# Magnitude bounds for the expert and down weights: squared sums on the scalar engine and a root on GPSIMD replace the vector engine's absolute-max reductions

A Trainium2 kernel in raw Bass, reviewed for correctness before it was run.

## The reference

~~~python
import numpy as np
import jax
import jax.numpy as jnp
def _softmax(x, axis=-1):
    return jax.nn.softmax(x, axis=axis)
def _gelu(x):
    return jax.nn.gelu(x, approximate=True)
def _silu(x):
    return jax.nn.silu(x)
def _sigmoid(x):
    return jax.nn.sigmoid(x)
def _layernorm(x, axis=-1, eps=1e-05):
    m = jnp.mean(x, axis=axis, keepdims=True)
    v = jnp.var(x, axis=axis, keepdims=True)
    return (x - m) / jnp.sqrt(v + eps)
def _scatter_add(tgt, idx, src, axis=0):
    return tgt.at[idx].add(src)
def _segment_sum(src, seg, n):
    return jax.ops.segment_sum(src, seg, n)
kernel_name = 'mk_flamingo_gated_d1_seqx_r2_745614'
def setup_inputs(seed: int=0):
    np.random.seed(seed)
    _w = jnp.asarray
    def _rec_inputs():
        import jax
        import jax.numpy as jnp
        _rk = jax.random.key(seed)
        x = -0.0002928 + 1 * jax.random.normal(jax.random.fold_in(_rk, 1), (2, 2048, 512), jnp.float32)
        _lenS = 2048 - jax.random.randint(jax.random.fold_in(_rk, 7), (2,), 0, max(1, 2048 // 4) + 1, jnp.int32)
        _lenS2 = 128 - jax.random.randint(jax.random.fold_in(_rk, 8), (2,), 0, max(1, 128 // 4) + 1, jnp.int32)
        _ctx_1024P = jax.random.normal(jax.random.fold_in(_rk, 11), (2, 16, 512), jnp.float32)
        _ctx_1024c = jax.random.dirichlet(jax.random.fold_in(_rk, 511), 0.3 * jnp.ones((16,), jnp.float32), (2, 128))
        _ctx_1024t = jnp.einsum('bsk,bkd->bsd', _ctx_1024c, _ctx_1024P)
        _ctx_1024t = _ctx_1024t * jax.lax.rsqrt(jnp.mean(jnp.square(_ctx_1024t)) + 1e-12) * 0.953939
        ctx_1024 = -1.39393e-06 + 0.999914 * (_ctx_1024t + 0.3 * jax.random.normal(jax.random.fold_in(_rk, 611), (2, 128, 512), jnp.float32))
        _validS = jnp.arange(2048)[None, :] < _lenS[:, None]
        _validS2 = jnp.arange(128)[None, :] < _lenS2[:, None]
        _causal = jnp.tril(jnp.ones((2048, 2048), dtype=bool))
        mask_Bx1x1xS2_ik0 = jnp.where(jnp.broadcast_to(_validS2[:, None, None, :], (2, 1, 1, 128)), 0, 1).astype(jnp.int32)
        mask_1x1xSxS2_ik0 = jnp.where(jnp.broadcast_to(_validS2[0:1, None, None, :], (1, 1, 2048, 128)), 0, 1).astype(jnp.int32)
        _g = jax.random.normal(jax.random.fold_in(_rk, 9001), (2, 1), jnp.float32)
        _g = jnp.sign(_g) * jnp.maximum(jnp.abs(_g), 1.0) + (_g == 0) * 1.0
        g_xattn = _g[0]
        g_ffn = _g[1]
        return (x, ctx_1024, mask_Bx1x1xS2_ik0, mask_1x1xSxS2_ik0, g_xattn, g_ffn)
    x, ctx_1024, mask_Bx1x1xS2_ik0, mask_1x1xSxS2_ik0, g_xattn, g_ffn = _rec_inputs()
    def _L0_xattn_setup():
        import jax, jax.numpy as jnp
        import numpy as np
        E, H = (512, 16)
        N, S, T = (2, 1024, 1024)
        key = jax.random.key(seed)
        ks = jax.random.split(key, 8)
        scale = 1.0 / np.sqrt(E)
        q = jax.random.normal(ks[0], (N, S, E), dtype=jnp.float32)
        k = jax.random.normal(ks[1], (N, T, E), dtype=jnp.float32)
        v = jax.random.normal(ks[2], (N, T, E), dtype=jnp.float32)
        pad_mask = jax.random.randint(ks[3], (N, 1, 1, T), 0, 2, dtype=jnp.int32)
        subsq_mask = jnp.tril(jnp.ones((S, T), dtype=jnp.int32))[None, None]
        Wq = jax.random.normal(ks[4], (E, E), dtype=jnp.float32) * scale
        Wk = jax.random.normal(ks[5], (E, E), dtype=jnp.float32) * scale
        Wv = jax.random.normal(ks[6], (E, E), dtype=jnp.float32) * scale
        bq = jnp.zeros((E,), dtype=jnp.float32)
        bk = jnp.zeros((E,), dtype=jnp.float32)
        bv = jnp.zeros((E,), dtype=jnp.float32)
        return {'query': q, 'key': k, 'value': v, 'pad_mask': pad_mask, 'subsq_mask': subsq_mask, 'Wq': Wq, 'bq': bq, 'Wk': Wk, 'bk': bk, 'Wv': Wv, 'bv': bv}
    _L0_xattn_all = _L0_xattn_setup()
    _L0_xattn_in = {k: v for k, v in _L0_xattn_all.items() if k in ('Wq', 'bq', 'Wk', 'bk', 'Wv', 'bv')}
    del _L0_xattn_all
    def _L0_ffn_setup():
        import jax, jax.numpy as jnp
        import numpy as np
        TOP_K = 2
        NUM_EXPERTS = 8
        key = jax.random.key(seed)
        ks = jax.random.split(key, 8)
        h, d, ds, E = (512, 256, 512, NUM_EXPERTS)
        s = 1.0 / np.sqrt(h)
        return {'x': jax.random.normal(ks[0], (2, 1024, h), jnp.float32), 'router': jax.random.normal(ks[1], (h, E), jnp.float32) * s, 'experts_gate': jax.random.normal(ks[2], (E, h, d), jnp.float32) * s, 'experts_up': jax.random.normal(ks[3], (E, h, d), jnp.float32) * s, 'experts_down': jax.random.normal(ks[4], (E, d, h), jnp.float32) * (1.0 / np.sqrt(d)), 'shared_gate': jax.random.normal(ks[5], (h, ds), jnp.float32) * s, 'shared_up': jax.random.normal(ks[6], (h, ds), jnp.float32) * s, 'shared_down': jax.random.normal(ks[7], (ds, h), jnp.float32) * (1.0 / np.sqrt(ds))}
    _L0_ffn_all = _L0_ffn_setup()
    _L0_ffn_in = {k: v for k, v in _L0_ffn_all.items() if k in ('router', 'experts_gate', 'experts_up', 'experts_down', 'shared_gate', 'shared_up', 'shared_down')}
    del _L0_ffn_all
    return {'x': x, 'ctx_1024': ctx_1024, 'mask_Bx1x1xS2_ik0': mask_Bx1x1xS2_ik0, 'mask_1x1xSxS2_ik0': mask_1x1xSxS2_ik0, 'g_xattn': g_xattn, 'g_ffn': g_ffn, 'L0_xattn_Wq': _L0_xattn_in['Wq'], 'L0_xattn_bq': _L0_xattn_in['bq'], 'L0_xattn_Wk': _L0_xattn_in['Wk'], 'L0_xattn_bk': _L0_xattn_in['bk'], 'L0_xattn_Wv': _L0_xattn_in['Wv'], 'L0_xattn_bv': _L0_xattn_in['bv'], 'L0_ffn_router': _L0_ffn_in['router'], 'L0_ffn_experts_gate': _L0_ffn_in['experts_gate'], 'L0_ffn_experts_up': _L0_ffn_in['experts_up'], 'L0_ffn_experts_down': _L0_ffn_in['experts_down'], 'L0_ffn_shared_gate': _L0_ffn_in['shared_gate'], 'L0_ffn_shared_up': _L0_ffn_in['shared_up'], 'L0_ffn_shared_down': _L0_ffn_in['shared_down']}
def reference(x, ctx_1024, mask_Bx1x1xS2_ik0, mask_1x1xSxS2_ik0, g_xattn, g_ffn, L0_xattn_Wq, L0_xattn_bq, L0_xattn_Wk, L0_xattn_bk, L0_xattn_Wv, L0_xattn_bv, L0_ffn_router, L0_ffn_experts_gate, L0_ffn_experts_up, L0_ffn_experts_down, L0_ffn_shared_gate, L0_ffn_shared_up, L0_ffn_shared_down):
    import jax
    import jax.numpy as jnp
    def _L0_xattn_ref(query, key, value, pad_mask, subsq_mask, Wq, bq, Wk, bk, Wv, bv):
        import jax, jax.numpy as jnp
        import numpy as np
        E, H = (512, 16)
        N, S, T = (2, 1024, 1024)
        n, s, e = query.shape
        t = value.shape[1]
        d = e // H
        q = (query @ Wq.T + bq).reshape(n, s, H, d).transpose(0, 2, 1, 3)
        k = (key @ Wk.T + bk).reshape(n, t, H, d).transpose(0, 2, 1, 3)
        v = (value @ Wv.T + bv).reshape(n, t, H, d).transpose(0, 2, 1, 3)
        att = jnp.einsum('bhsd,bhtd->bhst', q, k) / jnp.sqrt(jnp.float32(d))
        att = jnp.where(pad_mask == 0, jnp.float32(-1000000000.0), att)
        att = jnp.where(subsq_mask == 0, jnp.float32(-1000000000.0), att)
        prob = jax.nn.softmax(att, axis=-1)
        out = jnp.einsum('bhst,bhtd->bhsd', prob, v)
        return out.transpose(0, 2, 1, 3).reshape(n, s, e)
    def _L0_ffn_ref(x, router, experts_gate, experts_up, experts_down, shared_gate, shared_up, shared_down):
        import jax, jax.numpy as jnp
        import numpy as np
        TOP_K = 2
        NUM_EXPERTS = 8
        b, s, h = x.shape
        E = router.shape[1]
        shared_act = jax.nn.silu(jnp.einsum('bsh,hd->bsd', x, shared_gate))
        shared_up_out = jnp.einsum('bsh,hd->bsd', x, shared_up)
        shared_out = jnp.einsum('bsd,dh->bsh', shared_act * shared_up_out, shared_down)
        router_probs = jax.nn.softmax(jnp.einsum('bsh,he->bse', x, router), axis=-1)
        topk_probs, topk_idx = jax.lax.top_k(router_probs, TOP_K)
        coef = jnp.sum(jax.nn.one_hot(topk_idx, E, dtype=x.dtype) * topk_probs[..., None], axis=2)
        coef = coef.reshape(b * s, E)
        x_flat = x.reshape(b * s, h)
        gate = jnp.einsum('th,ehd->etd', x_flat, experts_gate)
        up = jnp.einsum('th,ehd->etd', x_flat, experts_up)
        expert_out = jnp.einsum('etd,edh->eth', jax.nn.silu(gate) * up, experts_down)
        routed = jnp.einsum('eth,te->th', expert_out, coef)
        return routed.reshape(b, s, h) + shared_out
    x = x + jnp.tanh(g_xattn[0]) * _L0_xattn_ref(_layernorm(x, axis=-1), ctx_1024, ctx_1024, mask_Bx1x1xS2_ik0, mask_1x1xSxS2_ik0, L0_xattn_Wq, L0_xattn_bq, L0_xattn_Wk, L0_xattn_bk, L0_xattn_Wv, L0_xattn_bv)
    x = x + jnp.tanh(g_ffn[0]) * _L0_ffn_ref(_layernorm(x, axis=-1), L0_ffn_router, L0_ffn_experts_gate, L0_ffn_experts_up, L0_ffn_experts_down, L0_ffn_shared_gate, L0_ffn_shared_up, L0_ffn_shared_down)
    return x
_drawn_inputs = setup_inputs
def setup_inputs(seed=0):
    import zlib
    import numpy as np
    out = dict(_drawn_inputs(seed))
    spreads = {'L0_xattn_bq': (0.0, 0.1), 'L0_xattn_bk': (0.0, 0.1), 'L0_xattn_bv': (0.0, 0.1)}
    factors = {}
    for name, (base, spread) in spreads.items():
        noise = np.random.default_rng([zlib.crc32(name.encode()), seed]).standard_normal(out[name].shape)
        drawn = base * np.exp(spread * noise) if base else spread * noise
        out[name] = jnp.asarray(drawn.astype(out[name].dtype))
    for name, factor in factors.items():
        out[name] = (out[name] * factor).astype(out[name].dtype)
    return out
~~~

## The kernel before

This version passed the check below.

Parts that the change does not touch are left out, as marked.

~~~python
from contextlib import ExitStack
import concourse.bass as bass
import numpy as np
from concourse import mybir
F32, F16 = mybir.dt.float32, mybir.dt.float16
I32, U32 = mybir.dt.int32, mybir.dt.uint32
ALU = mybir.AluOpType
ACT = mybir.ActivationFunctionType
AX = mybir.AxisListType
P = 128
B, S, E = 2, 2048, 512
T = 128
H, D = 16, 32
NX, DX, DS, TOP = 8, 256, 512, 2
TOK = B * S
NT = TOK // P
EC = E // P
HG = H // EC
REGION = TOK
SLOTS = TOK * TOP // P + NX - 1
LISTS = (NX + 1) * REGION
EPS = 1e-5
MASKED = -1e30
LOWEST = -3e38
X_SCALE = 1024.0
W_TOP = 16384.0
H_TOP = 16384.0
TINY = 2.0 ** -100
SMALL = 2.0 ** -40
LO_UP = 2048.0
EXPONENT = 0x7F800000
def build(nc, x, ctx_t, pad, sub, gates, wq_t, wk_t, wv_t, bq, bk, bv, router, w_gu, w_down, s_gu, s_down, out):
# ... lines 33 to 35 left out
    HALF = NT // B
    x1_dram = nc.dram_tensor("x1_rows", [TOK, E], F32).ap()
    xn_dram = nc.dram_tensor("normed_rows", [TOK, E], F32).ap()
    xt_dram = nc.dram_tensor("normed_transposed", [HALF, P, 2 * E], F16).ap()
    list_dram = nc.dram_tensor("token_of_row", [LISTS, 1], I32).ap()
    y_dram = nc.dram_tensor("expert_rows", [SLOTS * P, E], F32).ap()
    with ExitStack() as ctx:
        def sb(name, shape, dt=F32):
            return ctx.enter_context(nc.sbuf_tensor(name, shape, dt))
        def sems(names):
            return [ctx.enter_context(nc.semaphore(n)) for n in names.split()]
        bank = [ctx.enter_context(nc.psum_tensor(f"bank{i}", [P, 512], F32)) for i in range(8)]
        SPREAD_COLS = 24
        CH = 2048
        XD = DX // P * E
        SD = DS // P * E
        EXPERT_CHUNKS, DOWN_CHUNKS = NX * EC * 2 * DX // CH, NX * XD // CH
        SHARED_AT = (EXPERT_CHUNKS + 1) * 2 * CH
        SDOWN_AT = SHARED_AT + 4 * CH
        weights = sb("weights", [P, (SDOWN_AT + 3 * SD) // 2])
        gu = weights[:, :].bitcast(F16)
        def slot(i):
            return weights[:, i * CH:(i + 1) * CH]
        def raw(i):
            return weights[:, bass.ds((i + 1) * CH, CH)]
        def halves(i):
# ... lines 62 to 64 left out
        swd = gu[:, SDOWN_AT:SDOWN_AT + 3 * SD].rearrange("p (a n) -> p a n", a=3)
        wq_raw, sd_raw = slot(EXPERT_CHUNKS), slot(2)
        ident = sb("ident", [P, P])
        ident16 = sb("ident16", [P, P], F16)
        before = sb("before", [P, P], F16)
        ones = sb("ones", [P, P], F16)
        pad_raw = sb("pad_raw", [P, B, T], I32)
        pad_bias = sb("pad_bias", [P, B, T])
        pad_keep = sb("pad_keep", [P, B, T])
        gate_raw = sb("gate_raw", [P, 2])
        gate = sb("gate", [P, 2])
        bq_s = sb("bq_s", [P, EC])
        bk_s = sb("bk_s", [P, EC])
        router_s = sb("router_s", [P, EC, NX])
        router_w = sb("router_w", [P, 2, EC, NX], F16)
        half_power = sb("half_power", [P, 1])
        peak = sb("peak", [P, P])
        peak_all = sb("peak_all", [P, SPREAD_COLS])
        peak_top = sb("peak_top", [P, 1])
        peak_diag = sb("peak_diag", [P, P])
        ones_f = sb("ones_f", [P, P])
        w_scale = sb("w_scale", [P, 6])
        w_back = sb("w_back", [P, 6])
        h_scale = sb("h_scale", [P, 1])
        half_back = sb("half_back", [P, 1])
        f_back = sb("f_back", [P, 1])
        expert_no = sb("expert_no", [P, NX])
        region_at = sb("region_at", [P, NX])
        token_no = sb("token_no", [P, HALF, B], I32)
# ... lines 94 to 103 left out
        ARENA = 23 * 1024
# ... lines 105 to 118 left out
        DOWN_END = (DOWN_CHUNKS + 1) * CH
# ... lines 120 to 128 left out
        MIXED_END = top[0]
# ... lines 130 to 154 left out
        LAST_LISTS = 8
# ... lines 156 to 169 left out
        def down_raw(i):
            if i in (0, 3):
                return slot(EXPERT_CHUNKS)
            at = {1: DOWN_CHUNKS, 2: DOWN_CHUNKS - 1}[i] * CH
            return arena[:, at:at + CH]
        def down_halves(i):
# ... lines 176 to 201 left out
        f_y = [[[row_at(4 * u + 2 * b + k) for k in range(TOP)] for b in range(B)] for u in range(2)]
        f_out = [[row_at(8 + 2 * u + b) for b in range(B)] for u in range(2)]
        small_in, kv_in, v_in, wq_in = sems("small_in kv_in v_in wq_in")
        shared_in, sdown_in, down_peak_in = sems("shared_in0 shared_in1"), *sems("sdown_in down_peak_in")
        expert_in, down_in = sems("expert_in0 expert_in1 expert_in2"), sems("down_in0 down_in1 down_in2 down_in3")
        x_here, res_here, xn2_out, x1_out, rows_out = (
            sems(f"{n}0 {n}1") for n in ("x_here", "res_here", "xn2_out", "x1_out", "rows_out"))
        x2t_out, s_x1_here, s_base_out, sp_passed = sems("x2t_out s_x1_here s_base_out sp_passed")
        sub_here, list_zero = sems("sub_here list_zero")
        id_here, xg_here = (sems(f"{n}0 {n}1 {n}2 {n}3") for n in ("id_here", "xg_here"))
        y_out = sems("y_out0 y_out1")
        f_x_here, f_x1_here, f_y_here, f_out_done = (sems(f"{n}0 {n}1") for n in ("f_x_here", "f_x1_here", "f_y_here", "f_out_done"))
        dve_passed, pool_passed, peak_step, peak_read = sems("dve_passed pool_passed peak_step peak_read")
        const_set, pool_set, peak_set, peak_moved, diag_ready, scale_set, prep_hi, prep_lo, kv_mm, kv_set, gate_set, router_hi, router_lo = sems(
            "const_set pool_set peak_set peak_moved diag_ready scale_set prep_hi prep_lo kv_mm kv_set gate_set router_hi router_lo")
        ln1_stats, ln1_mv, ln1_eps, ln1_std, ln1_norm, xn_ready = sems("ln1_stats ln1_mv ln1_eps ln1_std ln1_norm xn_ready")
        xt_done, hi_ready, lo_ready, q_done, q_ready = sems("xt_done hi_ready lo_ready q_done q_ready")
        sub_set, mask_half, mask_set = sems("sub_set mask_half mask_set")
        s_done, max_done, shift_done, exp_done, pt_done, pt_ready, av_done, neg_done = sems(
            "s_done max_done shift_done exp_done pt_done pt_ready av_done neg_done")
        inv_done, attn_done = sems("inv_done0 inv_done1"), sems("attn_done0 attn_done1")
        x1_ready, ln2_stats, ln2_mv, ln2_eps, ln2_std, xn2_ready = sems(
            "x1_ready ln2_stats ln2_mv ln2_eps ln2_std xn2_ready")
        x2t_done, x2t_hi_ready, x2t_ready, logits_done, logit_max, logit_shift, r_exp_done, r_inv_done, r_top_done = sems(
            "x2t_done x2t_hi_ready x2t_ready logits_done logit_max logit_shift r_exp_done r_inv_done r_top_done")
        r_idx_done, first_done, chosen_done, rank_done, at_row_done, row_f_done, row_ready, tok_ready, seen_done, seen_zero = sems(
            "r_idx_done first_done chosen_done rank_done at_row_done row_f_done row_ready tok_ready seen_done seen_zero")
        pass1_over, counts_done, scale_step, plan_step, plan_ready = sems(
            "pass1_over counts_done scale_step plan_step plan_ready")
        gt_done, g_hi_ready, g_lo_ready, gu_done, g_act_ready, g_h_ready, g_top_done, g_size_done, g_scale_done, g_h_hi_done, g_h_lo_done, g_ht_done, g_ht_ready, gd_done, g_y_ready = sems(
            "gt_done g_hi_ready g_lo_ready gu_done g_act_ready g_h_ready g_top_done g_size_done g_scale_done g_h_hi_done g_h_lo_done g_ht_done g_ht_ready gd_done g_y_ready")
        s_t_done, s_base_done = sems("s_t_done s_base_done")
        f_idx_ready, fu_done, f_act_ready, f_h_ready, f_h_hi_done, f_h_lo_done, fd_done, f_c0_done, f_c1_done, f_c2_done, f_out_ready = sems(
            "f_idx_ready fu_done f_act_ready f_h_ready f_h_hi_done f_h_lo_done fd_done f_c0_done f_c1_done f_c2_done f_out_ready")
        def tile(J, v, lag, deep=2, span=2):
            return span * J + (v - lag), span // deep * J + (v - lag) // deep, (v - lag) % deep
        def live(n, total):
            return not isinstance(n, int) or 0 <= n < total
        def need(eng, sem, value):
            if not isinstance(value, int) or value > 0:
                eng.wait_ge(sem, value)
        def hold(eng, passed_by, *waits):
            for sem, value in waits:
                need(eng, sem, value)
            if not all(isinstance(value, int) for _, value in waits):
                eng.sem_inc(passed_by, 1)
        def pipeline(eng, body, total, lag, span=2, beside=None, inside=None, head=0, start=0):
# ... lines 249 to 263 left out
        RANK_AT = 64
        K_BANK = 2
        P_BANK, A_BANK, G_BANK, U_BANK = 4, 5, 6, 7
        LQ, LS = 2, 3
        LV, LX1, LX2, LR, LK = LS + 1, LS + 2, LS + 3, LS + 4, LS + 5
        LU, LG, LD, LB = LX2 + 1, LX2 + 2, LX2 + 3, LX2 + 4
        LAG2, LAG3, SPAN2 = 4, 4, 4
        HEAD1, SPAN1 = 16, 2
        FIRST = HALF
        SPLIT_J = HEAD1 // 2
        SPREAD_IT = HEAD1 - 1
        SPREAD_AT = 256
        PEAK_BANK = {1: G_BANK, 2: U_BANK, 3: P_BANK}
        SHARED_IT = 3
        LAST = LV
        N27, N28, N29, N30, N31 = range(NT - 5, NT)
        J27, J29, J31 = N27 // 2, N29 // 2, N31 // 2
        RANK_BANK = {N28: 1, N29: P_BANK, N30: P_BANK, N31: P_BANK}
        LOGIT_BANK = {N29: 1, N30: 1, N31: A_BANK}
        TURN_BANK = {N30: 2, N31: 3}
        UP_BANK, GATE_BANK, DOWN_BANK = {J29: U_BANK, J31: 2}, {J29: G_BANK, J31: 3}, {J27: G_BANK, J29: G_BANK, J31: P_BANK}
        DOWN_PEAKS = {5: (0, 1), 6: (2,), 7: (3,)}
        EXPERT_PEAKS = {8: (6,), 9: (7, 2), 10: (3,), 11: (4,), 12: (5,), 13: (0,), 14: (1,)}
        EXPERT_IT = 13
        SHARED_HI, SDOWN_HI, SMALL_HI, EXPERT_HI, DOWN_HI = 1, 3, 4, 5, 5 + EXPERT_CHUNKS
        SHARED_LO, SDOWN_LO, EXPERT_LO, DOWN_LO = 1, 3, 4, 4 + EXPERT_CHUNKS
        ALL_HI, ALL_LO = DOWN_HI + DOWN_CHUNKS, DOWN_LO + DOWN_CHUNKS
        def expert_group(i):
            return 0 if i >= 6 else 1 if i >= 2 else 2
        def list_at(n, u):
# ... lines 294 to 307 left out
        def _(sp):
# ... lines 309 to 352 left out
            def beside(it):
                if it == 1:
                    sp.dma_start(wv_s, wv_t).then_inc(v_in, 16)
                if it == NT:
                    sp.wait_ge(prep_lo, EXPERT_LO + EXPERT_CHUNKS)
                    load_down(0)
            def store_x1(n):
# ... lines 360 to 369 left out
            load_down(2)
            sp.wait_ge(prep_lo, DOWN_LO + 1)
            load_down(3)
            store_xn(N30)
# ... lines 374 to 412 left out
                    body3((it - SLOTS) // 2, (it - SLOTS) % 2)
            pipeline(sp, body2, SLOTS, LAG2, SPAN2, beside=beside2)
            pipeline(sp, body3, HALF, LAG3, start=LAG2)
        @block.gpsimd
        def _(pool):
            g = nc.gpsimd
            g.memset(ident[:, :], 0.0).then_inc(pool_set, 1)
            g.memset(ones[:, :], 1.0).then_inc(pool_set, 1)
            g.memset(half_power[:, :], -0.5).then_inc(pool_set, 1)
            g.memset(zeros_i[:, :], 0).then_inc(pool_set, 1)
            g.memset(seen[:, :], 0.0).then_inc(seen_zero, 1)
            g.memset(ones_f[:, :], 1.0).then_inc(pool_set, 1)
            g.memset(peak[:, :], 0.0).then_inc(pool_set, 1)
            pool.wait_ge(pool_set, 6)
            pool.dma_start(list_dram.rearrange("(p n) a -> p (n a)", p=P), zeros_i[:, :]).then_inc(list_zero, 16)
            g.affine_select(out=ident[:, :], in_=ident[:, :], compare_op=ALU.not_equal, fill=1.0, base=0,
                            pattern=[[-1, P]], channel_multiplier=1).then_inc(const_set, 1)
            g.affine_select(out=before[:, :], in_=ones[:, :], compare_op=ALU.is_gt, fill=0.0, base=0,
                            pattern=[[1, P]], channel_multiplier=-1).then_inc(const_set, 1)
            g.iota(expert_no[:, :], [[1, NX]], base=0, channel_multiplier=0, allow_small_or_imprecise_dtypes=True).then_inc(const_set, 1)
            g.iota(region_at[:, :], [[REGION, NX]], base=0, channel_multiplier=0, allow_small_or_imprecise_dtypes=True).then_inc(const_set, 1)
            g.iota(token_no[:, :, :], [[P, HALF], [S, B]], base=0, channel_multiplier=1).then_inc(const_set, 1)
            g.iota(step_at[:, :], [[P, NT]], base=0, channel_multiplier=0, allow_small_or_imprecise_dtypes=True).then_inc(const_set, 1)
            g.iota(slot_no[:, :], [[1, SLOTS]], base=0, channel_multiplier=0, allow_small_or_imprecise_dtypes=True).then_inc(const_set, 1)
            g.iota(upto_e[:, :, :], [[1, NX], [-1, NX]], base=0, channel_multiplier=0, allow_small_or_imprecise_dtypes=True).then_inc(const_set, 1)
            pool.wait_ge(small_in, 96)
            pool.wait_ge(const_set, 8)
            g.tensor_scalar(upto_e[:, :, :], upto_e[:, :, :], 0.0, None, ALU.is_ge).then_inc(const_set, 1)
            g.tensor_scalar(pad_bias[:, :, :], pad_raw[:, :, :], 0.0, MASKED, ALU.is_equal, ALU.mult).then_inc(const_set, 1)
            pool.wait_ge(const_set, 10)
            g.tensor_scalar(pad_keep[:, :, :], pad_bias[:, :, :], 0.0, None, ALU.is_equal).then_inc(const_set, 1)
            pool.wait_ge(const_set, 11)
            pool.wait_ge(list_zero, 16)
            def rows_of(n, j, u):
                at = list_at(n, u)
                if at == u:
                    need(pool, rows_out[u], 16 * TOP * j)
                g.tensor_copy(tok_i[at], token_no[:, :, :].rearrange("p j b -> p (j b)")[:, bass.ds(n, 1)]).then_inc(tok_ready, 1)
                hold(pool, pool_passed, (tok_ready, n + 1), (row_ready, n + 1))
                for k in range(TOP):
                    g.indirect_dma_start(list_dram, bass.IndirectOffsetOnAxis(ap=row_i[at][:, k:k + 1], axis=0),
                                         tok_i[at], None).then_inc(rows_out[u], 16)
            def second_norm(n, u):
                hold(pool, pool_passed, (ln2_mv, n + 1))
                g.tensor_scalar(norm2[u][:, 0:1], mv2[u][:, 1:2], EPS, None, ALU.add).then_inc(ln2_eps, 1)
                pool.wait_ge(ln2_eps, n + 1)
                g.tensor_tensor(norm2[u][:, 1:2], norm2[u][:, 0:1], half_power[:, :], ALU.pow).then_inc(ln2_std, 1)
            def body(J, v):
                def shift(k):
                    n, j, u = tile(J, v, LS)
                    if live(n, NT):
                        pool.wait_ge(max_done, group(n, k))
                        sc = score[u].rearrange("p (h t) -> p h t", h=H)[:, k * HG:(k + 1) * HG, :]
                        mx = peaks_of[u][:, k * HG:(k + 1) * HG].unsqueeze(2).to_broadcast([P, HG, T])
# ... lines 467 to 469 left out
                if live(n, NT):
                    if u == 0:
                        hold(pool, pool_passed, (sub_here, 16 * (j + 1)))
                        g.tensor_scalar(sub_bias, sub_raw, 0.0, MASKED, ALU.is_equal, ALU.mult).then_inc(sub_set, 1)
                    pool.wait_ge(sub_set, j + 1)
                    need(pool, max_done, group(n - 2, EC - 1))
                    g.tensor_tensor(mask_bias[u], sub_bias, pad_keep[:, u, :], ALU.mult).then_inc(mask_half, 1)
                shift(1)
                if live(n, NT):
                    pool.wait_ge(mask_half, n + 1)
                    g.tensor_tensor(mask_bias[u], mask_bias[u], pad_bias[:, u, :], ALU.add).then_inc(mask_set, 1)
                shift(2)
                n, j, u = tile(J, v, LX1)
                if live(n, NT):
                    second_norm(n, u)
                n, j, u = tile(J, v, 0)
                if live(n, NT):
                    hold(pool, pool_passed, (ln1_mv, n + 1))
                    g.tensor_scalar(norm[u][:, 0:1], mv[u][:, 1:2], EPS, None, ALU.add).then_inc(ln1_eps, 1)
                    pool.wait_ge(ln1_eps, n + 1)
                    g.tensor_tensor(norm[u][:, 1:2], norm[u][:, 0:1], half_power[:, :], ALU.pow).then_inc(ln1_std, 1)
                    hold(pool, pool_passed, (ln1_std, n + 1))
                    g.tensor_scalar(norm[u][:, 2:3], mv[u][:, 0:1], norm[u][:, 1:2], -1.0, ALU.mult, ALU.mult).then_inc(ln1_norm, 1)
                n, j, u = tile(J, v, LK)
                if live(n, NT):
                    rows_of(n, j, u)
            pipeline(pool, body, NT, LAST, head=HEAD1)
            second_norm(N31, 1)
            for n in (N28, N29, N30, N31):
                rows_of(n, n // 2, n % 2)
            g.drain().then_inc(pass1_over, 1)
            pool.wait_ge(pass1_over, 5)
            def body2(J, v):
                s, j, u = tile(J, v, 0, 4, SPAN2)
                if live(s, SLOTS):
                    hold(pool, pool_passed, (gt_done, s - 3), (id_here[u], 16 * (j + 1)))
                    g.indirect_dma_start(xg[u], None, xn_dram, bass.IndirectOffsetOnAxis(ap=id_in[u], axis=0)).then_inc(xg_here[u], 16)
            def body3(J, v):
                n, j, u = tile(J, v, 1)
                if live(n, HALF):
                    need(pool, f_y_here[u], 16 * B * TOP * j)
                    g.tensor_copy(f_idx[u], row_all[:, bass.ds(n * (B * TOP), B * TOP)]).then_inc(f_idx_ready, 1)
                    hold(pool, pool_passed, (f_idx_ready, n + 1), (f_out_ready, B * (n - 1)))
                    for b in range(B):
                        for k in range(TOP):
# ... lines 515 to 517 left out
            def beside2(it):
                if it == SLOTS + 1:
                    for u in range(2):
                        pool.wait_ge(y_out[u], 16 * ((SLOTS + 1 - u) // 2))
                if it >= SLOTS:
                    body3((it - SLOTS) // 2, (it - SLOTS) % 2)
            pipeline(pool, body2, SLOTS, LAG2, SPAN2, beside=beside2)
            pipeline(pool, body3, HALF, LAG3, start=LAG2)
        @block.scalar
        def _(act):
# ... lines 528 to 536 left out
            def body(J, v):
# ... lines 538 to 549 left out
                n, j, u = tile(J, v, LD)
                if live(n, NT) and u == 1:
                    act.wait_ge(f_h_ready, j + 1)
                    need(act, fd_done, j)
# ... lines 554 to 571 left out
                if live(n, NT):
                    act.wait_ge(logit_shift, n + 1)
                    need(act, r_idx_done, n)
                    a.activation(r_exp, bank[1][:, 0:NX], ACT.Exp, scale=w_back[:, 4:5], bias=logit_neg, accum_out=r_sum).then_inc(r_exp_done, 1)
                if isinstance(J, int):
                    midway(SPAN1 * J + v)
                elif v == 0:
                    split_high(J)
# ... lines 580 to 582 left out
                if live(n, NT):
                    act.wait_ge(x2t_done, n + 1)
                    need(act, logits_done, n - 1)
                    if u == 0:
                        need(act, x2t_out, 16 * j)
                    else:
                        need(act, fu_done, j)
                    a.activation(x2t[u][:, 0:E], bank[1][:, :], ACT.Copy, scale=X_SCALE).then_inc(x2t_hi_ready, 1)
                take_probs(3)
                n, j, u = tile(J, v, LG)
                if live(n, NT) and u == 1:
                    act.wait_ge(fu_done, j + 1)
                    need(act, f_h_lo_done, j)
# ... lines 596 to 612 left out
            def load_expert(i):
                act.dma_start(raw(i), expert_src(i)).then_inc(expert_in[expert_group(i)], 16)
            def beside(it):
                if it == 0:
                    for i in range(2):
                        act.dma_start(slot(i), shared_src(i)).then_inc(shared_in[i], 16)
                    act.dma_start(sd_raw, s_down_flat).then_inc(sdown_in, 16)
                if it == 1:
                    for i in range(DOWN_CHUNKS):
                        act.dma_start(slot(3 + i), down_src(i)).then_inc(down_peak_in, 16)
                if it == 3:
                    act.wait_ge(prep_lo, 1)
                    for i in (6, 7):
                        load_expert(i)
                if it == SHARED_IT + 2:
                    act.wait_ge(scale_set, 3)
                    a.activation(shared_halves(0)[0], slot(0), ACT.Copy, scale=w_scale[:, 5:6]).then_inc(prep_hi, 1)
                if it == 7:
                    act.wait_ge(peak_step, 3 + DOWN_CHUNKS)
                    for i in range(2, 6):
                        load_expert(i)
                if it == 9:
                    act.wait_ge(prep_lo, SDOWN_LO + 1)
                    for i in range(2):
                        load_expert(i)
                if it == SPREAD_IT:
                    act.wait_ge(scale_set, 6)
            def midway(it):
                if it == SHARED_IT + 3:
                    a.activation(shared_halves(1)[0], slot(1), ACT.Copy, scale=w_scale[:, 5:6]).then_inc(prep_hi, 1)
                if it == SHARED_IT + 4:
                    act.wait_ge(scale_set, 4)
                    a.activation(swd[:, 0, :], sd_raw, ACT.Copy, scale=w_scale[:, 3:4]).then_inc(prep_hi, 1)
                if it == SHARED_IT + 5:
                    act.wait_ge(prep_hi, SDOWN_HI + 1)
                    a.activation(swd[:, 2, :], swd[:, 0, :], ACT.Copy, scale=1.0 / LO_UP).then_inc(prep_hi, 1)
            def down_high(i):
                act.wait_ge(prep_lo, DOWN_LO + (3 if i == 3 else 0))
                act.wait_ge(down_in[i], 16)
                a.activation(down_halves(i)[0], by_expert(down_raw(i)), ACT.Copy, scale=w_scale[:, 2:3]).then_inc(prep_hi, 1)
            def split_high(J):
                i = J - SPLIT_J
                act.wait_ge(prep_lo, EXPERT_LO + i)
                a.activation(halves(i)[0], raw(i), ACT.Copy, scale=w_scale[:, 1:2]).then_inc(prep_hi, 1)
            def router_exp(n):
                act.wait_ge(logit_shift, n + 1)
                act.wait_ge(r_idx_done, n)
                a.activation(r_exp, bank[LOGIT_BANK[n]][:, 0:NX], ACT.Exp, scale=w_back[:, 4:5], bias=logit_neg, accum_out=r_sum).then_inc(r_exp_done, 1)
            def shared_tanh(j):
                act.wait_ge(fu_done, j + 1)
# ... lines 663 to 731 left out
                    shared_high(J31)
                if it == 1:
                    down_high(3)
                if it >= SLOTS:
                    body3((it - SLOTS) // 2, (it - SLOTS) % 2)
            pipeline(act, body2, SLOTS, LAG2, SPAN2, beside=beside2)
            pipeline(act, body3, HALF, LAG3, start=LAG2)
            for u in range(2):
                act.wait_ge(f_out_done[u], 16 * B * (HALF // 2))
        @block.vector
        def _(dve):
            d = nc.vector
            dve.wait_ge(pool_set, 6)
            d.memset(vaug[:, :, :, D:D + 1], 1.0)
            dve.wait_ge(wq_in, 16)
            d.tensor_reduce(peak[:, 0:1], wq_raw, AX.X, ALU.max, apply_absolute_value=True)
            dve.wait_ge(small_in, 96)
            d.tensor_reduce(peak[:, 19:20], router_s[:, :, :].rearrange("p c n -> p (c n)"), AX.X, ALU.max, apply_absolute_value=True).then_inc(peak_set, 1)
            scales, scaled = [0], [0]
            def top_peaks(k):
                dve.wait_ge(peak_moved, 2 * k - 1)
                d.tensor_reduce(peak_top[:, :], bank[PEAK_BANK[k]][:, 0:P], AX.X, ALU.max).then_inc(scale_step, 1)
                scales[0] += 1
                dve.wait_ge(scale_step, scales[0])
                d.tensor_scalar(peak_diag[:, :], ident[:, :], peak_top[:, :], None, ALU.mult).then_inc(diag_ready, 1)
            def all_peaks(k):
                dve.wait_ge(peak_moved, 2 * k)
                d.tensor_copy(peak_all[:, :], bank[PEAK_BANK[k]][:, SPREAD_AT:SPREAD_AT + SPREAD_COLS]).then_inc(peak_read, 1)
                dve.wait_ge(peak_read, k)
            def scale_of(i, col, least=TINY):
                d.tensor_scalar(w_back[:, i:i + 1], peak_all[:, col:col + 1], least, None, ALU.max).then_inc(scale_step, 1)
# ... lines 763 to 770 left out
                dve.wait_ge(scale_step, scales[0])
                back = 1.0 / W_TOP if i in (2, 3) else 1.0 / (W_TOP * X_SCALE)
                d.tensor_scalar(w_back[:, i:i + 1], w_back[:, i:i + 1], back, None, ALU.mult)
                d.tensor_scalar(w_scale[:, i:i + 1], w_scale[:, i:i + 1], W_TOP, None, ALU.mult).then_inc(scale_set, 1)
# ... lines 775 to 780 left out
            def query_weights():
                dve.wait_ge(router_hi, 1)
                d.scalar_tensor_tensor(router_w[:, 1], router_s[:, :, :], w_scale[:, 4:5], router_w[:, 0], ALU.mult, ALU.subtract).then_inc(router_lo, 1)
                dve.wait_ge(prep_hi, 1)
                d.scalar_tensor_tensor(wq[:, 1, :], wq_raw, w_scale[:, 0:1], wq[:, 0, :], ALU.mult, ALU.subtract).then_inc(prep_lo, 1)
            def keys_and_values():
                dve.wait_ge(small_in, 96)
# ... lines 788 to 933 left out
            peaks_taken = [0]
            def largest(col, w):
                peaks_taken[0] += 1
                d.tensor_reduce(peak[:, col:col + 1], w, AX.X, ALU.max, apply_absolute_value=True).then_inc(peak_step, 1)
            def whole_peaks(*ranges):
                dve.wait_ge(peak_step, peaks_taken[0])
                for col, a, b in ranges:
                    last = d.tensor_reduce(peak[:, col:col + 1], peak[:, a:b], AX.X, ALU.max)
                last.then_inc(peak_set, 1)
            def shared_low(i):
                dve.wait_ge(prep_hi, SHARED_HI + i + 1)
                hi, lo = shared_halves(i)
                d.scalar_tensor_tensor(lo, slot(i), w_scale[:, 5:6], hi, ALU.mult, ALU.subtract).then_inc(prep_lo, 1)
            def down_low(i):
                hi, lo = down_halves(i)
                dve.wait_ge(prep_hi, DOWN_HI + i + 1)
                d.scalar_tensor_tensor(lo, by_expert(down_raw(i)), w_scale[:, 2:3], hi, ALU.mult, ALU.subtract).then_inc(prep_lo, 1)
            def beside(it):
                if it == 0:
                    query_weights()
                if it == 1:
                    dve.wait_ge(shared_in[0], 16)
                    largest(1, slot(0))
                if it == 2:
                    keys_and_values()
                if it == SHARED_IT + 1:
                    top_peaks(2)
                if it == SHARED_IT + 2:
# ... lines 962 to 968 left out
                    link(d.tensor_scalar(f_back[:, :], f_back[:, :], gate[:, 1:2], None, ALU.mult))
                if it == EXPERT_IT + 2:
                    scale_of(1, 16, SMALL)
                    scale_of(2, 17)
            def midway(it):
                if it == SHARED_IT:
                    dve.wait_ge(shared_in[1], 16)
                    largest(2, slot(1))
                if it == SHARED_IT + 1:
                    dve.wait_ge(sdown_in, 16)
                    largest(3, sd_raw)
                    whole_peaks((21, 1, 3))
                if it == SHARED_IT + 3:
                    shared_low(0)
                if it == SHARED_IT + 4:
                    shared_low(1)
                if it == SHARED_IT + 5:
                    dve.wait_ge(prep_hi, SDOWN_HI + 1)
                    d.scalar_tensor_tensor(swd[:, 1, :], sd_raw, w_scale[:, 3:4], swd[:, 0, :], ALU.mult, ALU.subtract).then_inc(prep_lo, 1)
                for i in DOWN_PEAKS.get(it, ()):
                    dve.wait_ge(down_peak_in, 16 * DOWN_CHUNKS)
                    largest(4 + i, slot(3 + i))
                for i in EXPERT_PEAKS.get(it, ()):
                    dve.wait_ge(expert_in[expert_group(i)], 64 if expert_group(i) == 1 else 32)
                    largest(8 + i, raw(i))
                if it == EXPERT_IT + 1:
                    whole_peaks((16, 8, 8 + EXPERT_CHUNKS), (17, 4, 4 + DOWN_CHUNKS))
            def split_low(J):
                i = J - SPLIT_J
                hi, lo = halves(i)
                dve.wait_ge(prep_hi, EXPERT_HI + i + 1)
                d.scalar_tensor_tensor(lo, raw(i), w_scale[:, 1:2], hi, ALU.mult, ALU.subtract).then_inc(prep_lo, 1)
            steps = [0]
            def link(ins):
                steps[0] += 1
                ins.then_inc(plan_step, 1)
                dve.wait_ge(plan_step, steps[0])
            def plan():
                dve.wait_ge(counts_done, 1)
# ... lines 1008 to 1206 left out
        def _(pe):
            t = nc.tensor
            def transposes(dst, src, count):
                for c in range(count):
                    last = t.transpose(dst[:, c * P:(c + 1) * P], src[:, c * P:(c + 1) * P],
                                       (ident16 if src.dtype == F16 else ident)[:, :])
                return last
            def split_product(dst, hi, lo, w_hi, w_lo, chunks=EC):
                for c in range(chunks):
                    rows = slice(c * P, (c + 1) * P)
                    t.matmul(dst, hi[:, rows], w_hi(c), start=(c == 0), stop=False)
                    t.matmul(dst, hi[:, rows], w_lo(c), start=False, stop=False)
                    last = t.matmul(dst, lo[:, rows], w_hi(c), start=False, stop=(c == chunks - 1))
                return last
            def turn_peaks(k):
                pe.wait_ge(peak_set, k)
                t.transpose(bank[PEAK_BANK[k]][:, 0:P], peak[:, :], ident[:, :]).then_inc(peak_moved, 1)
            def spread_peaks(k):
                pe.wait_ge(diag_ready, k)
                t.matmul(bank[PEAK_BANK[k]][:, SPREAD_AT:SPREAD_AT + SPREAD_COLS], ones_f[:, :], peak_diag[:, 0:SPREAD_COLS],
                         start=True, stop=True).then_inc(peak_moved, 1)
            pe.wait_ge(const_set, 1)
            pe.wait_ge(pool_set, 6)
            turn_peaks(1)
            spread_peaks(1)
            pe.wait_ge(kv_in, 32)
            for co in range(EC):
                for ci in range(EC):
                    last = t.matmul(bank[K_BANK + co][:, 0:B * T], wk_s[:, ci, co * P:(co + 1) * P], ctx_s[:, ci, :],
                                    start=(ci == 0), stop=(ci == EC - 1))
            last.then_inc(kv_mm, 1)
            def values():
                pe.wait_ge(v_in, 16)
                for b in range(B):
                    for ci in range(EC):
# ... lines 1242 to 1244 left out
            def it_is_first(n, k):
                return isinstance(n, int) and n == 0 and k == 0
            def shared(c, part, half, dc):
                at = (2 * c + part) * DS + dc * P
# ... lines 1249 to 1266 left out
            def body(J, v):
# ... lines 1268 to 1302 left out
                def queries(chunks):
                    n, j, u = tile(J, v, LQ)
                    if live(n, NT):
                        pe.wait_ge(lo_ready, n + 1)
                        if it_is_first(n, chunks[0]):
                            pe.wait_ge(prep_lo, 1)
                        for co in chunks:
                            dst = bank[0][:, co * P:(co + 1) * P]
# ... lines 1311 to 1318 left out
                def shared_up(half):
                    n, j, u = tile(J, v, LU + half)
                    if live(n, NT) and u == 1:
                        if half == 0:
                            pe.wait_ge(x2t_ready, n + 1)
                            need(pe, f_h_ready, j)
                            if isinstance(j, int) and j == 0:
                                pe.wait_ge(prep_lo, SHARED_LO + 2)
                        shared_product(bank[U_BANK], x2t[u], 1, (2 * half, 2 * half + 1))
                def shared_rest(half):
# ... lines 1329 to 1336 left out
                    if live(n, NT) and u == 1:
                        if half == 0:
                            pe.wait_ge(f_h_lo_done, j + 1)
                            if isinstance(j, int) and j == 0:
                                pe.wait_ge(prep_lo, SDOWN_LO + 1)
                                pe.wait_ge(prep_hi, SMALL_HI + 1)
                        last = shared_down(bank[G_BANK][:, :], s_h_hi, s_h_lo, (2 * half, 2 * half + 1))
# ... lines 1344 to 1392 left out
            def beside(it):
# ... lines 1394 to 1401 left out
                if it == EXPERT_IT + 2:
                    pe.wait_ge(peak_read, 3)
            def turn_rows(n):
                pe.wait_ge(xn2_ready, n + 1)
# ... lines 1406 to 1447 left out
            pe.wait_ge(pass1_over, 5)
            pe.wait_ge(prep_lo, DOWN_LO)
            pe.wait_ge(plan_ready, 2)
            def body2(J, v):
# ... lines 1452 to 1473 left out
                if live(s, SLOTS):
# ... lines 1475 to 1477 left out
                    if isinstance(s, int) and s == 0:
                        pe.wait_ge(prep_lo, ALL_LO)
                    split_product(bank[6 + u][:, :], g_ht[:, 0:DX], g_ht[:, DX:2 * DX],
                                  lambda c: down[:, bass.ds(e * (2 * XD) + c * E, E)],
# ... lines 1482 to 1512 left out
def kernel(**inputs):
# ... lines 1514 to 1545 left out
    args = [nc.dram_tensor(k, v.shape, mybir.dt.from_np(v.dtype), kind="ExternalInput").ap() for k, v in arrays.items()]
    out = nc.dram_tensor("out", (B, S, E), F32, kind="ExternalOutput").ap()
# ... lines 1548 to 1551 left out
~~~

## The change

The change takes twelve 2048-wide absolute-max reductions off the vector engine during the head of pass one. The scalar engine squares each weight chunk with `accum_out`, giving a per-partition sum of squares, and GPSIMD raises the twelve sums to the power 0.5 into `peak[:, 4:16]`. The root of a sum of squares is never below the largest magnitude, so it still serves as a safe bound for the fp16 scales. The existing `whole_peaks` and spreading steps then run as before.

~~~diff
--- before.py
+++ after.py
@@ -77,8 +77,10 @@
         bk_s = sb("bk_s", [P, EC])
         router_s = sb("router_s", [P, EC, NX])
         router_w = sb("router_w", [P, 2, EC, NX], F16)
         half_power = sb("half_power", [P, 1])
+        root_power = sb("root_power", [P, EXPERT_CHUNKS + DOWN_CHUNKS])
+        squares = sb("squares", [P, EXPERT_CHUNKS + DOWN_CHUNKS])
         peak = sb("peak", [P, P])
         peak_all = sb("peak_all", [P, SPREAD_COLS])
         peak_top = sb("peak_top", [P, 1])
         peak_diag = sb("peak_diag", [P, P])
@@ -210,9 +212,9 @@
         sub_here, list_zero = sems("sub_here list_zero")
         id_here, xg_here = (sems(f"{n}0 {n}1 {n}2 {n}3") for n in ("id_here", "xg_here"))
         y_out = sems("y_out0 y_out1")
         f_x_here, f_x1_here, f_y_here, f_out_done = (sems(f"{n}0 {n}1") for n in ("f_x_here", "f_x1_here", "f_y_here", "f_out_done"))
-        dve_passed, pool_passed, peak_step, peak_read = sems("dve_passed pool_passed peak_step peak_read")
+        dve_passed, pool_passed, peak_step, peak_read, squares_done, roots_done = sems("dve_passed pool_passed peak_step peak_read squares_done roots_done")
         const_set, pool_set, peak_set, peak_moved, diag_ready, scale_set, prep_hi, prep_lo, kv_mm, kv_set, gate_set, router_hi, router_lo = sems(
             "const_set pool_set peak_set peak_moved diag_ready scale_set prep_hi prep_lo kv_mm kv_set gate_set router_hi router_lo")
         ln1_stats, ln1_mv, ln1_eps, ln1_std, ln1_norm, xn_ready = sems("ln1_stats ln1_mv ln1_eps ln1_std ln1_norm xn_ready")
         xt_done, hi_ready, lo_ready, q_done, q_ready = sems("xt_done hi_ready lo_ready q_done q_ready")
@@ -421,10 +423,11 @@
             g.memset(half_power[:, :], -0.5).then_inc(pool_set, 1)
             g.memset(zeros_i[:, :], 0).then_inc(pool_set, 1)
             g.memset(seen[:, :], 0.0).then_inc(seen_zero, 1)
             g.memset(ones_f[:, :], 1.0).then_inc(pool_set, 1)
+            g.memset(root_power[:, :], 0.5).then_inc(pool_set, 1)
             g.memset(peak[:, :], 0.0).then_inc(pool_set, 1)
-            pool.wait_ge(pool_set, 6)
+            pool.wait_ge(pool_set, 7)
             pool.dma_start(list_dram.rearrange("(p n) a -> p (n a)", p=P), zeros_i[:, :]).then_inc(list_zero, 16)
             g.affine_select(out=ident[:, :], in_=ident[:, :], compare_op=ALU.not_equal, fill=1.0, base=0,
                             pattern=[[-1, P]], channel_multiplier=1).then_inc(const_set, 1)
             g.affine_select(out=before[:, :], in_=ones[:, :], compare_op=ALU.is_gt, fill=0.0, base=0,
@@ -492,8 +495,11 @@
                     g.tensor_scalar(norm[u][:, 2:3], mv[u][:, 0:1], norm[u][:, 1:2], -1.0, ALU.mult, ALU.mult).then_inc(ln1_norm, 1)
                 n, j, u = tile(J, v, LK)
                 if live(n, NT):
                     rows_of(n, j, u)
+                if isinstance(J, int) and SPAN1 * J + v == EXPERT_IT + 1:
+                    pool.wait_ge(squares_done, EXPERT_CHUNKS + DOWN_CHUNKS)
+                    g.tensor_tensor(peak[:, 4:4 + EXPERT_CHUNKS + DOWN_CHUNKS], squares[:, :], root_power[:, :], ALU.pow).then_inc(roots_done, 1)
             pipeline(pool, body, NT, LAST, head=HEAD1)
             second_norm(N31, 1)
             for n in (N28, N29, N30, N31):
                 rows_of(n, n // 2, n % 2)
@@ -627,9 +633,10 @@
                 if it == SHARED_IT + 2:
                     act.wait_ge(scale_set, 3)
                     a.activation(shared_halves(0)[0], slot(0), ACT.Copy, scale=w_scale[:, 5:6]).then_inc(prep_hi, 1)
                 if it == 7:
-                    act.wait_ge(peak_step, 3 + DOWN_CHUNKS)
+                    act.wait_ge(peak_step, 3)
+                    act.wait_ge(squares_done, DOWN_CHUNKS)
                     for i in range(2, 6):
                         load_expert(i)
                 if it == 9:
                     act.wait_ge(prep_lo, SDOWN_LO + 1)
@@ -637,8 +644,15 @@
                         load_expert(i)
                 if it == SPREAD_IT:
                     act.wait_ge(scale_set, 6)
             def midway(it):
+                for i in DOWN_PEAKS.get(it, ()):
+                    act.wait_ge(down_peak_in, 16 * DOWN_CHUNKS)
+                    a.activation(slot(3 + i), slot(3 + i), ACT.Square, accum_out=squares[:, i:i + 1]).then_inc(squares_done, 1)
+                for i in EXPERT_PEAKS.get(it, ()):
+                    act.wait_ge(expert_in[expert_group(i)], 64 if expert_group(i) == 1 else 32)
+                    act.wait_ge(prep_lo, SHARED_LO + 1)
+                    a.activation(slot(0), raw(i), ACT.Square, accum_out=squares[:, 4 + i:5 + i]).then_inc(squares_done, 1)
                 if it == SHARED_IT + 3:
                     a.activation(shared_halves(1)[0], slot(1), ACT.Copy, scale=w_scale[:, 5:6]).then_inc(prep_hi, 1)
                 if it == SHARED_IT + 4:
                     act.wait_ge(scale_set, 4)
@@ -740,9 +754,9 @@
                 act.wait_ge(f_out_done[u], 16 * B * (HALF // 2))
         @block.vector
         def _(dve):
             d = nc.vector
-            dve.wait_ge(pool_set, 6)
+            dve.wait_ge(pool_set, 7)
             d.memset(vaug[:, :, :, D:D + 1], 1.0)
             dve.wait_ge(wq_in, 16)
             d.tensor_reduce(peak[:, 0:1], wq_raw, AX.X, ALU.max, apply_absolute_value=True)
             dve.wait_ge(small_in, 96)
@@ -984,15 +998,10 @@
                     shared_low(1)
                 if it == SHARED_IT + 5:
                     dve.wait_ge(prep_hi, SDOWN_HI + 1)
                     d.scalar_tensor_tensor(swd[:, 1, :], sd_raw, w_scale[:, 3:4], swd[:, 0, :], ALU.mult, ALU.subtract).then_inc(prep_lo, 1)
-                for i in DOWN_PEAKS.get(it, ()):
-                    dve.wait_ge(down_peak_in, 16 * DOWN_CHUNKS)
-                    largest(4 + i, slot(3 + i))
-                for i in EXPERT_PEAKS.get(it, ()):
-                    dve.wait_ge(expert_in[expert_group(i)], 64 if expert_group(i) == 1 else 32)
-                    largest(8 + i, raw(i))
                 if it == EXPERT_IT + 1:
+                    dve.wait_ge(roots_done, 1)
                     whole_peaks((16, 8, 8 + EXPERT_CHUNKS), (17, 4, 4 + DOWN_CHUNKS))
             def split_low(J):
                 i = J - SPLIT_J
                 hi, lo = halves(i)
@@ -1225,9 +1234,9 @@
                 pe.wait_ge(diag_ready, k)
                 t.matmul(bank[PEAK_BANK[k]][:, SPREAD_AT:SPREAD_AT + SPREAD_COLS], ones_f[:, :], peak_diag[:, 0:SPREAD_COLS],
                          start=True, stop=True).then_inc(peak_moved, 1)
             pe.wait_ge(const_set, 1)
-            pe.wait_ge(pool_set, 6)
+            pe.wait_ge(pool_set, 7)
             turn_peaks(1)
             spread_peaks(1)
             pe.wait_ge(kv_in, 32)
             for co in range(EC):
~~~

## The check

The check is the build for the chip, then a run in the instruction-level simulator with its race detector on. The run must end, and the outputs must be finite and agree with the reference within bounds. The ways it can end:

A. it passes
B. a data race: two accesses to the same memory (SBUF, PSUM or DRAM) that nothing orders, a PSUM bank conflict among them
C. a semaphore race: a wait that different increments can meet, or an increment or clear that is not ordered with a wait and can change what the wait sees
D. deadlock or hang: instructions wait on each other for ever, whether the build finds the cycle, the simulator stops, or the run times out
E. NaN or inf turns up in an output or on the way
F. wrong values: finite, but they differ from the reference by more than the check allows
G. a read of memory that was never written or still holds another tile's data, or an access out of bounds
H. the build refuses the kernel: no space, an operand or instruction that the hardware rules do not allow, or a check of the builder such as low-precision accumulation
I. the chip stops the program with an error

## The review, before the run

**Counts.** `EXPERT_CHUNKS` is 8 and `DOWN_CHUNKS` is 4, so `squares` has 12 columns. `DOWN_PEAKS` names chunks 0–3 and `EXPERT_PEAKS` names 0–7, each once, so `squares_done` reaches 12. Down chunk i goes to `squares[:, i]` and then `peak[:, 4+i]`. Expert chunk i goes to `squares[:, 4+i]` and then `peak[:, 8+i]`. These match the ranges of `whole_peaks`; columns 16, 17, 19 and 21 are untouched. `peak_step` now ends at 3, which equals `peaks_taken[0]` and the new ACT wait. `pool_set` gets seven increments, and every visible wait says 7.

**ACT waiting on itself at trip 7.** `act.wait_ge(squares_done, DOWN_CHUNKS)` is in `beside(7)`, and the fourth square is in ACT's `midway(7)`. This is safe only if `beside` follows the body. The old vector code shows that it does. `top_peaks(2)` in `beside(4)` needs `peak_moved` 3, which needs `peak_set` 2, which comes from `whole_peaks` in `midway(4)` on the same engine. The reverse order would have hung the passing version.

**Slots 3–6.** Squaring in place destroys the down weights, but this copy served only the peaks. Experts 2–5 overwrite these slots after `squares_done` 4, and the down weights are loaded again later.

**Slot 0 as dump.** Its last foreign reader is `shared_low(0)`, which brings `prep_lo` to 2; ACT waits for `SHARED_LO + 1` = 2. The next tenant is `halves(0)`, assuming the elided helper packs chunk i into slot i. ACT reaches it after `scale_set` 6, and the vector engine has by then passed `roots_done`. Both are ordered behind all twelve squares.

**Writes of slot 0 among the squares.** Chunks 7 and 2 at trip 9 write it back to back with no wait on `squares_done`. ScalarE is a strict FIFO according to the Trainium skill's TensorE page, and nobody reads the dump. Existing code also relies on in-order completion: the final `w_back` write is covered only by the increment on the later `w_scale` write. A detector strict about write-after-write on one engine could still object.

**`peak`.** PE's second transpose reads all of `peak`. That read reaches the pool write through `peak_moved` 3, `scale_set` 3, ACT's `beside(5)`, the later squares and `squares_done`. The pool write reaches the vector read through `roots_done`.

**DMA visibility.** ACT waits for 32, 64 and 32 on the three expert groups, which equals their full loads. `split_low` inherits this through `prep_hi`.

**Least trusted: trip 14.** The vector engine's `midway(14)` blocks on `roots_done`. Pool issues the root at the end of its body(14). Before that it needs `max_done` for tile 11, `ln2_mv` for 9, `ln1_mv` for 14 and `row_ready` for 6, all from the vector engine. ACT needs `logit_shift` for tile 7 before its own `midway(14)`.

If any vector step for these comes after that engine's `midway`, the wait is a cycle. The vector body is elided. ACT calls `midway` after the router exponent and before the x2t copy. A matching place on the vector engine would leave only x2t and later work behind it. That is plausible but not proved.

**Numerics.** Gate and up entries have deviation about 0.044, so a 2048-element norm is about 2.0 against a maximum near 0.22. Scaled weights shrink about tenfold. Typical high parts stay in the hundreds and low parts near 0.1, well inside fp16. Router weights are unaffected, so the top-2 choice does not move. Sums are positive, so the root is finite.

**Legality and space.** Pool `pow` on two SBUF operands and `accum_out` on an activation already occur in the kernel. The new tiles add 96 bytes per partition. The listed semaphores rise from about 150 to 152.

Chances: A 52%, B 12%, C 2%, D 24%, E 1%, F 4%, G 1%, H 3%, I 1%.

Forecast: A

## The result

The version failed with a data race.

~~~text
RaceCondition: Single-core race (core 0)
WRITE(weights) without proper synchronization with prior op WRITE(weights) which is Activation instruction #143, but this WRITE is only synchronized with Activation instructions through #137.
Prior Instruction I-1913 : ACT Activation wait:S[prep_lo]>=2 out=[dt.float32@weights_set:[[25600, 128], [1, 2048]], dt.float32@squares_set+11:[[12, 128], [1, 1]]] in=[dt.float32@weights_set+16384:[[25600, 128], [1, 2048]], 0, 1, 0] func=ActivationFunctionType.Square  update:S[squares_done]++1
Current Instruction I-1916 : ACT Activation wait:S[prep_lo]>=2 out=[dt.float32@weights_set:[[25600, 128], [1, 2048]], dt.float32@squares_set+6:[[12, 128], [1, 1]]] in=[dt.float32@weights_set+6144:[[25600, 128], [1, 2048]], 0, 1, 0] func=ActivationFunctionType.Square  update:S[squares_done]++1
~~~

## The repair

A later version passed the same check. Against the failing version:

~~~diff
--- before.py
+++ after.py
@@ -279,19 +279,19 @@
         SHARED_IT = 3
         LAST = LV
         N27, N28, N29, N30, N31 = range(NT - 5, NT)
         J27, J29, J31 = N27 // 2, N29 // 2, N31 // 2
         RANK_BANK = {N28: 1, N29: P_BANK, N30: P_BANK, N31: P_BANK}
         LOGIT_BANK = {N29: 1, N30: 1, N31: A_BANK}
         TURN_BANK = {N30: 2, N31: 3}
         UP_BANK, GATE_BANK, DOWN_BANK = {J29: U_BANK, J31: 2}, {J29: G_BANK, J31: 3}, {J27: G_BANK, J29: G_BANK, J31: P_BANK}
         DOWN_PEAKS = {5: (0, 1), 6: (2,), 7: (3,)}
-        EXPERT_PEAKS = {8: (6,), 9: (7, 2), 10: (3,), 11: (4,), 12: (5,), 13: (0,), 14: (1,)}
+        EXPERT_PEAKS = {8: (6,), 9: (7, 2), 10: (3,), 11: (4,), 12: (5, 0), 13: (1,)}
         EXPERT_IT = 13
         SHARED_HI, SDOWN_HI, SMALL_HI, EXPERT_HI, DOWN_HI = 1, 3, 4, 5, 5 + EXPERT_CHUNKS
         SHARED_LO, SDOWN_LO, EXPERT_LO, DOWN_LO = 1, 3, 4, 4 + EXPERT_CHUNKS
         ALL_HI, ALL_LO = DOWN_HI + DOWN_CHUNKS, DOWN_LO + DOWN_CHUNKS
         def expert_group(i):
             return 0 if i >= 6 else 1 if i >= 2 else 2
         def list_at(n, u):
             return 2 + n - (NT - LAST_LISTS) if isinstance(n, int) and n >= NT - LAST_LISTS else u
         w_gu_flat = w_gu.rearrange("p x c n -> p (x c n)")
@@ -490,19 +490,19 @@
                     hold(pool, pool_passed, (ln1_mv, n + 1))
                     g.tensor_scalar(norm[u][:, 0:1], mv[u][:, 1:2], EPS, None, ALU.add).then_inc(ln1_eps, 1)
                     pool.wait_ge(ln1_eps, n + 1)
                     g.tensor_tensor(norm[u][:, 1:2], norm[u][:, 0:1], half_power[:, :], ALU.pow).then_inc(ln1_std, 1)
                     hold(pool, pool_passed, (ln1_std, n + 1))
                     g.tensor_scalar(norm[u][:, 2:3], mv[u][:, 0:1], norm[u][:, 1:2], -1.0, ALU.mult, ALU.mult).then_inc(ln1_norm, 1)
                 n, j, u = tile(J, v, LK)
                 if live(n, NT):
                     rows_of(n, j, u)
-                if isinstance(J, int) and SPAN1 * J + v == EXPERT_IT + 1:
+                if isinstance(J, int) and SPAN1 * J + v == EXPERT_IT:
                     pool.wait_ge(squares_done, EXPERT_CHUNKS + DOWN_CHUNKS)
                     g.tensor_tensor(peak[:, 4:4 + EXPERT_CHUNKS + DOWN_CHUNKS], squares[:, :], root_power[:, :], ALU.pow).then_inc(roots_done, 1)
             pipeline(pool, body, NT, LAST, head=HEAD1)
             second_norm(N31, 1)
             for n in (N28, N29, N30, N31):
                 rows_of(n, n // 2, n % 2)
             g.drain().then_inc(pass1_over, 1)
             pool.wait_ge(pass1_over, 5)
             def body2(J, v):
@@ -638,26 +638,30 @@
                     act.wait_ge(squares_done, DOWN_CHUNKS)
                     for i in range(2, 6):
                         load_expert(i)
                 if it == 9:
                     act.wait_ge(prep_lo, SDOWN_LO + 1)
                     for i in range(2):
                         load_expert(i)
                 if it == SPREAD_IT:
                     act.wait_ge(scale_set, 6)
+            squares_taken = [0]
             def midway(it):
                 for i in DOWN_PEAKS.get(it, ()):
                     act.wait_ge(down_peak_in, 16 * DOWN_CHUNKS)
                     a.activation(slot(3 + i), slot(3 + i), ACT.Square, accum_out=squares[:, i:i + 1]).then_inc(squares_done, 1)
+                    squares_taken[0] += 1
                 for i in EXPERT_PEAKS.get(it, ()):
                     act.wait_ge(expert_in[expert_group(i)], 64 if expert_group(i) == 1 else 32)
                     act.wait_ge(prep_lo, SHARED_LO + 1)
+                    need(act, squares_done, squares_taken[0])
                     a.activation(slot(0), raw(i), ACT.Square, accum_out=squares[:, 4 + i:5 + i]).then_inc(squares_done, 1)
+                    squares_taken[0] += 1
                 if it == SHARED_IT + 3:
                     a.activation(shared_halves(1)[0], slot(1), ACT.Copy, scale=w_scale[:, 5:6]).then_inc(prep_hi, 1)
                 if it == SHARED_IT + 4:
                     act.wait_ge(scale_set, 4)
                     a.activation(swd[:, 0, :], sd_raw, ACT.Copy, scale=w_scale[:, 3:4]).then_inc(prep_hi, 1)
                 if it == SHARED_IT + 5:
                     act.wait_ge(prep_hi, SDOWN_HI + 1)
                     a.activation(swd[:, 2, :], swd[:, 0, :], ACT.Copy, scale=1.0 / LO_UP).then_inc(prep_hi, 1)
             def down_high(i):
~~~

## Which parts matter

Each of these was run through the same check:

- the repair without its part at lines 288 to 288 (from `EXPERT_PEAKS = {8: (6,), 9: (7, 2), 10: (3,), 11: (4,), 12: (5,), 13: `) of the failing version: deadlocked ("DeadlockException: Deadlock detected! / simulate(): machine quiescent with 9 timeline(s) still parked — deadlock: /   core 0 I-1047: parked on SemWait { wait: SyncWait { sync_type: semaphore, id: 153, ant_name: Some("squares_done"), wait_mode: sem_ge_imm, wait_value: Some(12), wait_reg: None }, receive_overhead_ns: 35 }")
- the repair without its part at lines 499 to 499 (from `if isinstance(J, int) and SPAN1 * J + v == EXPERT_IT + 1:`) of the failing version: deadlocked ("DeadlockException: Deadlock detected! / simulate(): machine quiescent with 19 timeline(s) still parked — deadlock: /   core 0 I-1058: parked on SemWait { wait: SyncWait { sync_type: semaphore, id: 183, ant_name: Some("max_done"), wait_mode: sem_ge_imm, wait_value: Some(47), wait_reg: None }, receive_overhead_ns: 35 }")
- only the part of the repair at lines 288 to 288 (from `EXPERT_PEAKS = {8: (6,), 9: (7, 2), 10: (3,), 11: (4,), 12: (5,), 13: `) of the failing version: failed with a data race, as before
- only the part of the repair at lines 499 to 499 (from `if isinstance(J, int) and SPAN1 * J + v == EXPERT_IT + 1:`) of the failing version: failed with a data race, as before
- only the part of the repair at lines 647 to 647 (from `def midway(it):`) of the failing version: failed with a data race, as before
- the repair without its part at lines 651 to 651 (from `for i in EXPERT_PEAKS.get(it, ()):`) of the failing version: failed with a data race, as before

## Why

**The two instructions.** The prior write fills `squares_set+11` and reads `weights_set+16384`. Expert chunk i goes to `squares[:, 4 + i:5 + i]`, so column 11 is i = 7, and `raw(7)` starts at (7+1)·2048 = 16384. The current write fills column 6 and reads 6144 = (2+1)·2048, so it is i = 2. `EXPERT_PEAKS` has `9: (7, 2)`, so both come from the same call of ACT's `midway`, one loop step apart.

**The overlap.** Both use `a.activation(slot(0), raw(i), ACT.Square, ...)`. Their main outputs are the same 2048 words at the start of `weights`. Between them stand only a wait on an `expert_in` semaphore, which a DMA raises, and `act.wait_ge(prep_lo, SHARED_LO + 1)`. That value, 2, is the one the first square already waited for. Neither wait depends on the first square's completion, and its own `squares_done` increment is not awaited before the second square. The detector therefore sees ACT ordered only through #137 when it overwrites the output of #143. Program order on one engine did not count as order for these two writes. Which instruction #137 is cannot be read from what is printed.

**What removes the race.** `need(act, squares_done, squares_taken[0])` before each expert square does so. Before chunk 2 the true count is four down squares plus chunks 6 and 7, so the wait is for 6.

The increment inside the `DOWN_PEAKS` loop, inserted at line 651, belongs to it. Without it the count before chunk 2 is 2, which the down squares have already met. That run failed with the race as before. The counter alone, at line 647, changes nothing by itself.

The dump in slot 0 has no visible reader. The wait therefore gives the checker an order between two writes of discarded data, and no printed value depends on it.

**A second fault behind it.** The moves at lines 288 and 499 do not touch the race: each alone still failed with it. Both are needed against a deadlock.

- *Root left at trip 14.* The printed waiter needs `max_done` 47. Pool's `shift(k)` at trip 14 handles tile 14 − `LS` = 11. With `group` counting four per tile from 1 (its definition is left out), 4·11 + 2 + 1 = 47 is `shift(2)`. In Pool's code `shift(2)` stands before the root. The vector engine waits for `roots_done` in its `midway(14)`. The deadlock fits if its step to 47 lies after that call: Pool then waits for the vector engine, and the vector engine for the root further down Pool's body. That vector code is left out.
- *Chunk 1 left at trip 14, root at trip 13.* The printed waiter needs `squares_done` 12, which is Pool's root wait, as no ACT wait on that semaphore goes above 11. The twelfth square is in ACT's `midway(14)`. Pool, parked at the end of body(13), has not begun body(14). That ACT is held before its twelfth square follows from the deadlock; whether by something from Pool's body(14) or by the vector engine parked on `roots_done`, and at which wait, cannot be read from the printed lines.

With both moves the last square is in ACT's `midway(13)`, Pool's root ends body(13), and the vector engine asks at trip 14. This is a real cure.

The failing version also has the root at Pool's trip 14 and the same vector wait. It should deadlock once the race is ordered. That combination was not run.

## On a chip

The race itself should do no harm: both squares write discarded data into slot 0, and their sums go to different columns, so only the checker objects; this rests on the visible code. The wait cycle behind it would hang a chip too if the failing version contains it, which rests on the code and the simulator runs of parts, none of them on a chip.

## The review in hindsight

The review found the exact pair: "Chunks 7 and 2 at trip 9 write it back to back with no wait on `squares_done`." It then excused it because ScalarE is a strict FIFO and nobody reads the dump, added rightly that a detector strict about write-after-write on one engine could still object, and gave B only 12%. Those arguments concern values and issue order; the check asks for a recorded order.

The precedent it offered does not carry over. The `w_back` and `w_scale` writes touch different tensors, and the later increment serves another reader; neither overwrites the other's bytes. The visible code pointed the other way. ACT waits on its own `prep_hi` before reading `swd[:, 0, :]`, Pool on its own `pool_set` before the in-place `affine_select`, and the vector engine on its own `scale_step`. In these places the kernel orders same-engine dependences on the same bytes explicitly, and the new expert squares did not.

Its least-trusted place, trip 14, was well chosen. It named `max_done` for tile 11 and the condition for a cycle, and the run without the line 499 move parked on `max_done` 47. The deciding vector lines are left out.

## What to carry to other kernels

When discarded outputs of the scalar, vector or GPSIMD engine share one dump buffer, check each consecutive pair of writes, same engine included: this race detector wants the later write ordered behind the earlier write's completion, directly or through other waits or by an explicit drain, even if nobody reads the data. When such a wait counts a shared semaphore, include every increment already made by other loops; leaving out four made the wait empty. When a step moves to other engines inside a software pipeline, place each producer and waiter in code order within its trip, since both partial schedules here deadlocked.
